# A change to a kernel

A Trainium2 kernel in raw Bass. Each change is traced through the code before it is run; then its result is given, and at the end why.

## The inputs

From the reference program:

~~~python
kernel_name = 'mk_adj_preln_d2_adj_r2_3d5ef0'
~~~

The reference program's inputs, by name, type and shape:

~~~text
x: float32 [3327, 256]
adj: float32 [3327, 3327]
L0_gnn_W_sa: float32 [256, 256]
L0_gnn_a_sa: float32 [1, 512]
L0_gnn_W_gcnb: float32 [256, 256]
L0_gnn_b_gcnb: float32 [256]
L0_gnn_Wa: float32 [1, 512]
L0_gnn_ba: float32 [1]
L0_gnn_Wb: float32 [1, 512]
L0_gnn_bb: float32 [1]
L1_gnn_W_stack: float32 [2, 256, 512]
~~~

## The kernel

This version passes the check below. Parts that the changes do not touch are left out, as marked.

~~~python
from contextlib import ExitStack
import concourse.bass as bass
from concourse import mybir
F32 = mybir.dt.float32
F32R = mybir.dt.float32r
U8 = mybir.dt.uint8
ALU = mybir.AluOpType
ACT = mybir.ActivationFunctionType
AX = mybir.AxisListType.X
P = 128
N = 3327
T = (N + P - 1) // P
NP = T * P
D = 256
K = D // P
PAIRS = T // 2
LAYERS = 2
SLOPE = 0.01
EPS_LN = 1e-5
EPS_DEN = 1e-5
GX = D + 2
HX = D + 4
WC = GX + HX + 2
UNITS = T // 2
PART_J = [(0, 16), (16, T)]
C = 512
CHUNKS = (N + C - 1) // C
WIDTH = [C] * (CHUNKS - 1) + [NP - C * (CHUNKS - 1)]
REAL = [C] * (CHUNKS - 1) + [N - C * (CHUNKS - 1)]
BODY = 2 * CHUNKS
WHT_STORES = ((PAIRS + 1) // 2, PAIRS // 2)
LEAD = 14
def ring(slots, last=()):
    def build(steps):
        whole = (steps - len(last)) if last else steps
        return [i % slots for i in range(whole)] + list(last)
    return build
def before(slots, i):
    n = len(slots)
    j = i - 1
    while slots[j % n] != slots[i]:
        j -= 1
    return j
STAGE = ring(6, [3])(UNITS)
WORK1 = ring(5)(UNITS)
HALF1 = ring(3, [1])(UNITS)
SBANK = ring(5)(BODY)
TBANK = ring(2)(BODY)
WORK2 = ring(5)(BODY)
HALF2 = ring(3)(BODY)
ORDER = "S0 W5 T0 S1 W6 T1 S2 S3 T2 W0 S4 T3 W1 S5 T4 W2 S6 T5 W3 T6 W4".split()
EVACUATE = {0: (1,), 1: (2, 3), 2: (4,), 3: (5,), 4: (6,)}
def two_graph_blocks(nc, xt, adjt, wx, rows, wst, out):
    ctx = ExitStack()
    with ctx:
        def sb(name, shape, dt):
            return ctx.enter_context(nc.sbuf_tensor(name, shape, dt))
        def sem(name):
            return ctx.enter_context(nc.semaphore(name))
        adj8_d = nc.dram_tensor("adj8_scratch", [PAIRS, P, T, 2 * P], U8).ap()
        whT_d = nc.dram_tensor("whT_scratch", [T, P, 2 * K * P], F32).ap()
        x1_d = nc.dram_tensor("x1_scratch", [T, P, D], F32).ap()
        X = sb("X", [P, T, D], F32)
        RA = sb("RA", [P, T, 516], F32R)
        RB = sb("RB", [P, T * 516], F32R)
        G = RB[:, :].rearrange("p (t c) -> p t c", t=T)
        WsT = RB[:, 0:2 * K * NP].rearrange("p (s k n) -> p s k n", s=2, k=K)
        ROW = sb("ROW", [P, 2, NP], F32)
        SLB = ROW[:, 0, :]
        STG = ROW[:, 1, 0:6 * C].rearrange("p (s c) -> p s c", s=6)
        WRAW0 = ROW[:, 1, 0:2 * WC].rearrange("p (k c) -> p k c", k=K)
        AROW = ROW[:, 1, 2 * WC:2 * WC + 2 * D]
        WRAW1 = ROW[:, 0, 0:K * 2 * D].rearrange("p (k c) -> p k c", k=K)
        AF = sb("AF", [P, 5, C], F32)
        HN = AF[:, 0, :].rearrange("p (h c) -> p h c", h=2)
        FR = sb("FR", [P, 9, C], F32R)
        AH, AL, RR = 0, 3, 6
        HT = [FR[:, 2 * b:2 * b + 2, :].rearrange("p s (k n) -> p s k n", k=K) for b in range(2)]
        WHS = [FR[:, 4 + 2 * b:6 + 2 * b, :].rearrange("p h (s d n) -> p h s d n", s=2, d=K) for b in range(2)]
        WSL = FR[:, 8, :].rearrange("p (s k c) -> p s k c", s=2, k=K)
        A8 = sb("A8", [P, T, 2 * P], U8)
        WX = sb("WX", [P, 2, K, WC], F32R)
        PEB = sb("PEB", [P, 2, GX], F32)
        PAB = sb("PAB", [P, 2, GX], F32)
        BIAS = sb("BIAS", [P, GX], F32)
        IDN = sb("IDN", [P, P], F32)
        MV = sb("MV", [P, T, 2], F32)
        BN = sb("BN", [P, 2, 6], F32)
        LNT = sb("LNT", [P, 6, T], F32)
        RSTD, NMR = LNT[:, 4, :], LNT[:, 5, :]
        XA = sb("XA", [P, T, 2], F32)
        SR = sb("SR", [P, T], F32)
        COL = sb("COL", [P, 48], F32)
        WV = COL[:, 0:4].rearrange("p (s k) -> p s k", s=2)
        ZZ = COL[:, 4:8].rearrange("p (h c) -> p h c", h=2)
        SG = COL[:, 8:12].rearrange("p (h c) -> p h c", h=2)
        DN = COL[:, 12:14]
        CA = COL[:, 14:16]
        MX = COL[:, 16:16 + CHUNKS]
        SM = COL[:, 24:40].rearrange("p (h c) -> p h c", h=2)
        NMX = COL[:, 40:42]
        DEN = COL[:, 42:43]
        RIN = COL[:, 43:44]
        AG = COL[:, 44:48].rearrange("p (h c) -> p h c", h=2)
        PS = ctx.enter_context(nc.psum_tensor("PS", [P, 8, C], F32))
        x_in = [sem(f"x_in{i}") for i in range(2)]
        w_in = sem("w_in")
        const_in = sem("const_in")
        ident0 = sem("ident0")
        ident = sem("ident")
        stat = sem("stat")
        stat2 = sem("stat2")
        stat3 = sem("stat3")
        wv_step = sem("wv_step")
        w_ready = sem("w_ready")
        ln_in = sem("ln_in")
        ln_sqrt = sem("ln_sqrt")
        ln_step = sem("ln_step")
        ln_done = sem("ln_done")
        ones_set = sem("ones_set")
        hn_done = sem("hn_done")
# ... lines 122 to 140 left out
        lo_done = sem("lo_done")
# ... lines 142 to 151 left out
        x1_stored = sem("x1_stored")
        x_ready = sem("x_ready")
# ... lines 154 to 176 left out
        p_done = sem("p_done")
        t_done = sem("t_done")
        m_done = sem("m_done")
        ahi_done = sem("ahi_done")
        alo_done = sem("alo_done")
        av_done = sem("av_done")
        sum_step = sem("sum_step")
        rin_done = sem("rin_done")
        right_done = sem("right_done")
        o_read = sem("o_read")
        res_done = sem("res_done")
        x1_back = [sem(f"x1_back{i}") for i in range(2)]
        out_ready = sem("out_ready")
        out_stored = sem("out_stored")
        block = ctx.enter_context(nc.Block())
        stage_uses = [STAGE.count(s) for s in range(6)]
        def staged(pr, u):
            return pr * (16 * stage_uses[STAGE[u]]) + 16 * (STAGE[:u].count(STAGE[u]) + 1)
        @block.sync
        def _(sp):
            for b in range(2):
                sp.sem_inc(whT_stored[b], 16)
            sp.dma_start(BIAS[:, :], rows[:, 2 * D:2 * D + GX]).then_inc(const_in, 16)
            sp.dma_start(AROW, rows[:, 0:2 * D]).then_inc(w_in, 16)
            sp.dma_start(WRAW0[:, :, 0:GX + D + 2], wx).then_inc(w_in, 16)
            half = 14
            sp.dma_start(X[:, 0:half, :], xt[:, 0:half, :]).then_inc(x_in[0], 16)
            sp.dma_start(X[:, half:T, :], xt[:, half:T, :]).then_inc(x_in[1], 16)
            sp.wait_ge(w_ready, 2)
            def load_unit(pr, u, first):
                b, n = before(STAGE, u), STAGE[:u].count(STAGE[u])
                if not (first and n == 0):
                    read = sp.to_reg(pr * UNITS + (LEAD + b + 1))
                    stored = sp.to_reg(pr * (16 * stage_uses[STAGE[u]]) + 16 * n)
                    sp.wait_ge(w_ready, 2)
                    sp.wait_ge(adjr_done, read)
                    sp.wait_ge(masked, read)
                    sp.wait_ge(bytes_out[STAGE[u]], stored)
                sp.dma_start(STG[:, STAGE[u], :],
                             adjt[bass.ds(pr, 1), :, 2 * u:2 * u + 2, :].rearrange("o p j i -> p (o j i)"))\
                    .then_inc(stage_full[STAGE[u]], 16)
# ... lines 218 to 225 left out
            def store_whT(layer, pr, b):
                reached = sp.to_reg(layer * PAIRS + pr + (1 + LEAD))
                sp.wait_ge(w_ready, 2)
                sp.wait_ge(wtlo_done, reached)
                sp.dma_start(whT_d[bass.ds(2 * pr, 2), :, :].rearrange("t p f -> p t f"),
                             FR[:, 4 + 2 * b:6 + 2 * b, :].bitcast(F32)).then_inc(whT_stored[b], 16)
            with sp.Fori(0, LAYERS) as layer:
                reached = sp.to_reg(layer * (PAIRS * BODY) + (LEAD - CHUNKS))
                sp.wait_ge(w_ready, 2)
                sp.wait_ge(t_done, reached)
                sp.dma_start(WRAW1, wst[bass.ds(layer, 1), :, :, :].rearrange("o p k c -> p (o k) c"))\
                  .then_inc(w1_in, 16)
# ... lines 238 to 245 left out
                with sp.Fori(0, PAIRS) as pr:
                    for h in range(2):
                        reached = sp.to_reg(layer * (PAIRS * BODY) + pr * BODY + (LEAD + CHUNKS * (h - 1)))
                        sp.wait_ge(w_ready, 2)
                        sp.wait_ge(sc_done, reached)
                        sp.dma_start(FR[:, RR + h, :].bitcast(F32),
                                     whT_d[bass.ds(2 * pr + h, 1), :, :].rearrange("o p f -> p (o f)"))\
                          .then_inc(whT_full[h], 16)
                    for g, (j0, j1) in enumerate(PART_J):
                        reached = sp.to_reg(layer * (PAIRS * BODY) + pr * BODY
                                            + (LEAD - CHUNKS + (j1 * P + C - 1) // C))
                        sp.wait_ge(w_ready, 2)
                        sp.wait_ge(m_done, reached)
                        sp.dma_start(A8[:, j0:j1, :],
                                     adj8_d[bass.ds(pr, 1), :, j0:j1, :].rearrange("o p j i -> p (o j) i"))\
                          .then_inc(adj8_full[g], 16)
            sp.wait_ge(t_done, LEAD + LAYERS * PAIRS * BODY)
            back = ROW[:, :, :].rearrange("p h (t d) -> p (h t) d", d=D)
            for i, (t0, t1) in enumerate(((0, PAIRS), (PAIRS, T))):
                sp.dma_start(back[:, t0:t1, :], x1_d[t0:t1, :, :].rearrange("t p d -> p t d"))\
                  .then_inc(x1_back[i], 16)
            full = T - 1
            sp.wait_ge(out_ready, 1)
            sp.dma_start(out[0:PAIRS * P, :].rearrange("(t p) d -> p t d", p=P), X[:, 0:PAIRS, :])\
              .then_inc(out_stored, 16)
            sp.wait_ge(out_ready, 2)
            sp.dma_start(out[PAIRS * P:full * P, :].rearrange("(t p) d -> p t d", p=P), X[:, PAIRS:full, :])\
              .then_inc(out_stored, 16)
            sp.dma_start(out[full * P:N, :], X[0:N - full * P, full, :]).then_inc(out_stored, 16)
            sp.wait_ge(out_stored, 48)
            sp.wait_ge(x1_stored, 16 * PAIRS)
        @block.gpsimd
        def _(pool):
            pool.sem_inc(alo_done, LEAD)
            nc.gpsimd.memset(IDN[:, :], 0.0).then_inc(ident0, 1)
            nc.gpsimd.memset(RA[:, :, D:D + 1].bitcast(F32), 1.0).then_inc(ones_set, 1)
            nc.gpsimd.memset(RA[:, :, D + 1:D + 2].bitcast(F32), 0.0).then_inc(ones_set, 1)
            pool.wait_ge(ident0, 1)
            nc.gpsimd.affine_select(out=IDN[:, :], in_=IDN[:, :], compare_op=ALU.not_equal, fill=1.0,
                                    base=0, pattern=[[-1, P]], channel_multiplier=1).then_inc(ident, 1)
            pool.wait_ge(slb_done, PAIRS + LEAD)
            pool.wait_ge(h2lo_done, T + LEAD)
            pool.wait_ge(htlo_done, PAIRS)
            with pool.Fori(0, PAIRS) as pr:
                for u in range(UNITS):
                    s = WORK1[u]
                    reached = pool.to_reg(pr * UNITS + (LEAD + before(WORK1, u) + 1))
                    pool.wait_ge(ident, 1)
                    pool.wait_ge(lo_done, reached)
                    nc.gpsimd.tensor_tensor(
                        AF[:, s, :].rearrange("p (j i) -> p j i", j=2),
                        SLB[:, bass.ds(pr * 256, 256)].unsqueeze(1).broadcast_to([P, 2, 256]),
                        SR[:, 2 * u:2 * u + 2].unsqueeze(2).broadcast_to([P, 2, 256]),
                        ALU.add).then_inc(s_done, 1)
                    landed = pool.to_reg(staged(pr, u))
                    pool.wait_ge(ident, 1)
                    pool.wait_ge(stage_full[STAGE[u]], landed)
                    pool.wait_ge(ident, 1)
                    pool.dma_start(adj8_d[bass.ds(pr, 1), :, 2 * u:2 * u + 2, :].rearrange("o p j i -> p (o j i)"),
                                   STG[:, STAGE[u], :]).then_inc(bytes_out[STAGE[u]], 16)
            with pool.Fori(0, LAYERS) as layer:
                with pool.Fori(0, PAIRS) as pr:
                    pool.wait_ge(x_ready, layer * T + pr * 2 + 2)
                    pool.wait_ge(tp1_done, layer * PAIRS + pr + LEAD)
                    reached = pool.to_reg(layer * (PAIRS * BODY) + LEAD)
                    pool.wait_ge(ident, 1)
                    pool.wait_ge(av_done, reached)
                    nc.gpsimd.tensor_copy(HN, X[:, bass.ds(2 * pr, 2), :]).then_inc(hn1_done, 1)
                with pool.Fori(0, PAIRS) as pr:
                    for c in range(BODY):
                        w = WIDTH[c % CHUNKS]
                        pool.wait_ge(ahi_done, layer * (PAIRS * BODY) + pr * BODY + (c + 1))
                        nc.gpsimd.tensor_tensor(FR[:, AL + HALF2[c], 0:w], AF[:, WORK2[c], 0:w],
                                                FR[:, AH + HALF2[c], 0:w].bitcast(F32), ALU.subtract)\
                          .then_inc(alo_done, 1)
        @block.scalar
        def _(act):
            for s in (slb_done, adjr_done, e_copied):
                act.sem_inc(s, LEAD)
            act.wait_ge(ln_in, 1)
            nc.scalar.activation(LNT[:, 1, :], LNT[:, 0, :], ACT.Sqrt).then_inc(ln_sqrt, 1)
            def normalise(pr):
                act.wait_ge(tp_done, pr + LEAD)
                for h in range(2):
                    last = nc.scalar.activation(HN[:, h, :], X[:, bass.ds(2 * pr + h, 1), :].squeeze(1),
                                                ACT.Relu, scale=RSTD[:, bass.ds(2 * pr + h, 1)],
                                                bias=NMR[:, bass.ds(2 * pr + h, 1)])
                last.then_inc(hn_done, 1)
            def transposed_high(pr, b):
                act.wait_ge(tp_done, pr + 1 + LEAD)
                if not isinstance(pr, int):
                    act.wait_ge(h2_mm, pr * 2 - 2 + LEAD)
                nc.scalar.activation(HT[b][:, 0, :, :], PS[:, 4, :].rearrange("p (k n) -> p k n", k=K),
                                     ACT.Copy).then_inc(hthi_done, 1)
            def outputs_high(pr):
                act.wait_ge(sl_mm, pr + 1)
                nc.scalar.activation(SLB[:, bass.ds(pr * 256, 256)], PS[:, 5, 0:256], ACT.Copy)\
                  .then_inc(slb_done, 1)
                for h in range(2):
                    act.wait_ge(g_mm, pr * 2 + (h + 1))
                    nc.scalar.activation(G[:, bass.ds(2 * pr + h, 1), 0:GX].squeeze(1),
                                         PS[:, h, 0:GX], ACT.Copy).then_inc(ghi_done, 1)
                for h in range(2):
                    act.wait_ge(h2_mm, pr * 2 + (h + 1) + LEAD)
                    nc.scalar.activation(RA[:, bass.ds(2 * pr + h, 1), 0:D].squeeze(1),
                                         PS[:, 2 + h, 0:D], ACT.Copy).then_inc(h2hi_done, 1)
            act.wait_ge(ln_done, 1)
            normalise(0)
            transposed_high(0, 0)
# ... lines 355 to 361 left out
            def exp1(pr, u):
                q, i = u // UNITS, u % UNITS
                s = AF[:, WORK1[i], :]
                act.wait_ge(lr_done, pr * UNITS + (u + 1))
                nc.scalar.activation(s, s, ACT.Exp, scale=-1.0).then_inc(e_done, 1)
            def high1(pr, u):
                q, i = u // UNITS, u % UNITS
                free = LEAD + q * UNITS + before(HALF1, i) + 1
                act.wait_ge(mm_done, pr * UNITS + free)
                act.wait_ge(stage_full[STAGE[i]], staged(pr + q, i))
                nc.scalar.activation(FR[:, RR + HALF1[i], :], STG[:, STAGE[i], :], ACT.Copy)\
                  .then_inc(adjr_done, 1)
                act.wait_ge(masked, pr * UNITS + (LEAD + u + 1))
                nc.scalar.activation(FR[:, AH + HALF1[i], :], AF[:, WORK1[i], :], ACT.Copy).then_inc(hi_done, 1)
            def post_copy(pr):
                for h in range(2):
                    if h == 0:
                        act.wait_ge(first_done, pr + 1)
                    else:
                        act.wait_ge(mm_done, pr * UNITS + (LEAD + UNITS))
                    nc.scalar.activation(PEB[:, h, :], PS[:, h, 0:GX], ACT.Copy).then_inc(e_copied, 1)
            def post_gates(pr):
                act.wait_ge(z_ready, pr + 1)
                nc.scalar.activation(SG, ZZ, ACT.Tanh, scale=0.5).then_inc(sg_ready, 1)
            def post_sigmoid(pr):
                act.wait_ge(v_ready, pr + 1)
                nc.scalar.activation(PEB[:, :, 0:D], PEB[:, :, 0:D], ACT.Tanh, scale=0.5).then_inc(th_ready, 1)
            def post_store(pr):
                act.wait_ge(x1_ready, pr + 1)
                act.dma_start(x1_d[bass.ds(2 * pr, 2), :, :].rearrange("t p d -> p t d"),
                              X[:, bass.ds(2 * pr, 2), :]).then_inc(x1_stored, 16)
            def units_act(pr, post, more):
                for u in range(UNITS):
                    if u + 2 < UNITS or more:
                        exp1(pr, u + 2)
                    if u + 1 < UNITS or more:
                        high1(pr, u + 1)
                    if post and u == 0:
                        post_copy(pr - 1)
                    if post and u == 1:
                        post_gates(pr - 1)
                    if post and u == 3:
                        post_sigmoid(pr - 1)
                    if post and u == 6:
                        post_store(pr - 1)
            exp1(0, 0)
            exp1(0, 1)
            high1(0, 0)
            units_act(0, False, True)
            with act.Fori(1, PAIRS - 1) as pr:
                units_act(pr, True, True)
            units_act(PAIRS - 1, True, False)
            post_copy(PAIRS - 1)
            post_gates(PAIRS - 1)
            post_sigmoid(PAIRS - 1)
            post_store(PAIRS - 1)
            act.wait_ge(ln_in, 2)
            nc.scalar.activation(LNT[:, 1, :], LNT[:, 0, :], ACT.Sqrt).then_inc(ln_sqrt, 1)
            act.wait_ge(ln_done, 2)
            act.wait_ge(x1_stored, 16 * PAIRS)
            with act.Fori(0, PAIRS) as pr:
                for h in range(2):
                    x = X[:, bass.ds(2 * pr + h, 1), :].squeeze(1)
                    nc.scalar.activation(x, x, ACT.Relu, scale=RSTD[:, bass.ds(2 * pr + h, 1)],
                                         bias=NMR[:, bass.ds(2 * pr + h, 1)]).then_inc(x_ready, 1)
            def transposed_high2(base, pr, b):
                act.wait_ge(tp1_done, base + (pr + 1) + LEAD)
                if not isinstance(pr, int):
                    act.wait_ge(wh_mm, base + (pr - 1) + LEAD)
                nc.scalar.activation(HT[b][:, 0, :, :], PS[:, 7, :].rearrange("p (k n) -> p k n", k=K),
                                     ACT.Copy).then_inc(hthi1_done, 1)
# ... lines 433 to 446 left out
            def exps(tile, h, parts):
                if parts[0] == 0:
                    act.wait_ge(max_done, tile + 1)
                for c in parts:
                    r = ROW[:, h, c * C:c * C + REAL[c]]
                    nc.scalar.activation(r, r, ACT.Exp, bias=NMX[:, h:h + 1], accum_out=SM[:, h, c:c + 1])\
                      .then_inc(p_done, 1)
            def high2(chunks, c):
                w, s = WIDTH[c % CHUNKS], HALF2[c]
                act.wait_ge(m_done, chunks + (LEAD + c + 1))
                act.wait_ge(av_done, chunks + (LEAD + before(HALF2, c) + 1))
                nc.scalar.activation(FR[:, AH + s, 0:w], AF[:, WORK2[c], 0:w], ACT.Copy).then_inc(ahi_done, 1)
            def right_part(chunks, tile, h):
                act.wait_ge(av_done, chunks + (LEAD + CHUNKS * (h + 1)))
                act.wait_ge(rin_done, tile + (h + 1))
                nc.scalar.activation(PEB[:, h % 2, 0:D], PS[:, 7, D:2 * D], ACT.Copy, scale=RIN)\
                  .then_inc(right_done, 1)
            def steps_act(chunks, tile, first, last):
                for h in range(2):
                    for k in range(CHUNKS):
                        high2(chunks, h * CHUNKS + k)
                        if k == 0 and not (first and h == 0):
                            right_part(chunks, tile, h - 1)
                        if k >= CHUNKS - 3 and not (last and h == 1):
                            exps(tile + (h + 1), 1 - h, ((0, 1), (2, 3), (4, 5, 6))[k - (CHUNKS - 3)])
            with act.Fori(0, LAYERS) as layer:
                base = layer * PAIRS
                act.wait_ge(av_done, layer * (PAIRS * BODY) + LEAD)
                transposed_high2(base, 0, 0)
                with act.Fori(0, (PAIRS - 1) // 2) as half:
# ... lines 477 to 489 left out
        def _(dve):
# ... lines 491 to 494 left out
            for side in range(2):
                nc.vector.tensor_tensor(PEB[:, :, 0:D] if side == 0 else PAB[:, :, 0:D],
                                        WRAW0[:, :, GX:GX + D],
                                        AROW[:, side * D:(side + 1) * D].unsqueeze(1).broadcast_to([P, K, D]),
                                        ALU.mult).then_inc(wv_step, 1)
            dve.wait_ge(wv_step, 2)
            nc.vector.reduce_sum(WV[:, 0, :], PEB[:, :, 0:D], AX).then_inc(wv_step, 1)
            nc.vector.reduce_sum(WV[:, 1, :], PAB[:, :, 0:D], AX).then_inc(wv_step, 1)
            dve.wait_ge(wv_step, 4)
            nc.vector.tensor_copy(WRAW0[:, :, GX + D + 2:GX + D + 3], WV[:, 1, :].unsqueeze(2)).then_inc(wv_step, 1)
# ... lines 505 to 512 left out
            nc.vector.tensor_tensor(WX[:, 1, :, :], WRAW0, WX[:, 0, :, :].bitcast(F32), ALU.subtract)\
              .then_inc(w_ready, 1)
            def statistics(pr, count):
                for h in range(2):
                    last = nc.vector.bn_stats(BN[:, h, :], X[:, bass.ds(2 * pr + h, 1), :].squeeze(1))
                last.then_inc(stat, 1)
                reached = dve.to_reg(count + 1)
                dve.wait_ge(w_ready, 2)
                dve.wait_ge(stat, reached)
                for h in range(2):
                    last = nc.vector.bn_aggr(AG[:, h, :], BN[:, h, :])
                last.then_inc(stat2, 1)
                dve.wait_ge(stat2, count + 1)
                nc.vector.tensor_copy(MV[:, bass.ds(2 * pr, 2), :], AG).then_inc(stat3, 1)
                reached = dve.to_reg(count + 1)
                dve.wait_ge(w_ready, 2)
                dve.wait_ge(stat3, reached)
            def scales(n):
                v, sq, r, t = (LNT[:, i, :] for i in range(4))
                step = n * 6
                nc.vector.tensor_scalar(v, MV[:, :, 1], EPS_LN, None, ALU.add).then_inc(ln_in, 1)
                dve.wait_ge(ln_sqrt, n + 1)
                nc.vector.reciprocal(r, sq).then_inc(ln_step, 1)
                dve.wait_ge(ln_step, step + 1)
                nc.vector.tensor_tensor(t, v, r, ALU.mult).then_inc(ln_step, 1)
                dve.wait_ge(ln_step, step + 2)
                nc.vector.tensor_tensor(t, t, sq, ALU.add).then_inc(ln_step, 1)
                dve.wait_ge(ln_step, step + 3)
                nc.vector.tensor_scalar(t, t, 0.5, None, ALU.mult).then_inc(ln_step, 1)
                dve.wait_ge(ln_step, step + 4)
                nc.vector.reciprocal(RSTD, t).then_inc(ln_step, 1)
                dve.wait_ge(ln_step, step + 5)
                nc.vector.tensor_tensor(NMR, MV[:, :, 0], RSTD, ALU.mult).then_inc(ln_step, 1)
                dve.wait_ge(ln_step, step + 6)
                nc.vector.tensor_scalar(NMR, NMR, -1.0, None, ALU.mult).then_inc(ln_done, 1)
            dve.wait_ge(x_in[0], 16)
            with dve.Fori(0, 7) as pr:
                statistics(pr, pr)
            dve.wait_ge(x_in[1], 16)
            with dve.Fori(7, PAIRS) as pr:
                statistics(pr, pr)
            scales(0)
            def transposed_low(pr, b):
                dve.wait_ge(hthi_done, pr + 1)
                nc.vector.tensor_tensor(HT[b][:, 1, :, :], PS[:, 4, :].rearrange("p (k n) -> p k n", k=K),
                                        HT[b][:, 0, :, :].bitcast(F32), ALU.subtract).then_inc(htlo_done, 1)
            def outputs_low(pr):
                for h in range(2):
                    g = G[:, bass.ds(2 * pr + h, 1), :].squeeze(1)
                    dve.wait_ge(ghi_done, pr * 2 + (h + 1))
                    nc.vector.tensor_tensor(g[:, GX:2 * GX], PS[:, h, 0:GX], g[:, 0:GX].bitcast(F32),
                                            ALU.subtract).then_inc(glo_done, 1)
                for h in range(2):
                    ra = RA[:, bass.ds(2 * pr + h, 1), :].squeeze(1)
                    dve.wait_ge(h2hi_done, pr * 2 + (h + 1))
                    nc.vector.tensor_copy(XA[:, bass.ds(2 * pr + h, 1), :].squeeze(1), PS[:, 2 + h, D:D + 2])
# ... lines 569 to 578 left out
            def leaky1(pr, u):
                s = AF[:, WORK1[u % UNITS], :]
                dve.wait_ge(s_done, pr * UNITS + (u + 1))
                nc.vector.scalar_tensor_tensor(s, s, SLOPE, s, ALU.mult, ALU.max).then_inc(lr_done, 1)
            def mask1(pr, u):
                q, i = u // UNITS, u % UNITS
                s = AF[:, WORK1[i], :]
                dve.wait_ge(e_done, pr * UNITS + (u + 1))
                dve.wait_ge(stage_full[STAGE[i]], staged(pr + q, i))
                nc.vector.tensor_tensor(s, s, STG[:, STAGE[i], :], ALU.mult).then_inc(masked, 1)
            def low1(pr, u):
                dve.wait_ge(hi_done, pr * UNITS + (u + 1))
                nc.vector.tensor_tensor(FR[:, AL + HALF1[u], :], AF[:, WORK1[u], :],
                                        FR[:, AH + HALF1[u], :].bitcast(F32), ALU.subtract).then_inc(lo_done, 1)
            def post_bias(pr):
                for h in range(2):
                    if h == 0:
                        dve.wait_ge(first_done, pr + 1)
                    else:
                        dve.wait_ge(mm_done, pr * UNITS + (LEAD + UNITS))
                    nc.vector.tensor_tensor(PAB[:, h, :], PS[:, 2 + h, 0:GX], BIAS[:, :], ALU.add)\
                      .then_inc(a_copied, 1)
                dve.wait_ge(a_copied, pr * 2 + (LEAD + 2))
                dve.wait_ge(e_copied, pr * 2 + (LEAD + 2))
                nc.vector.tensor_tensor(ZZ, PAB[:, :, D:GX], XA[:, bass.ds(2 * pr, 2), :], ALU.add)\
                  .then_inc(z_ready, 1)
                nc.vector.tensor_scalar(DN, PEB[:, :, D], EPS_DEN, None, ALU.add).then_inc(post1, 1)
            def post_mix(pr):
                dve.wait_ge(post1, pr * 6 + 1)
                nc.vector.reciprocal(DN, DN).then_inc(post1, 1)
                dve.wait_ge(sg_ready, pr + 1)
                nc.vector.tensor_scalar(SG, SG, 0.5, 0.5, ALU.mult, ALU.add).then_inc(post1, 1)
                dve.wait_ge(post1, pr * 6 + 3)
                nc.vector.tensor_tensor(CA, SG[:, :, 0], DN, ALU.mult).then_inc(post1, 1)
                for h in range(2):
                    last = nc.vector.tensor_scalar(PAB[:, h, 0:D], PAB[:, h, 0:D], SG[:, h, 1:2], None, ALU.mult)
                last.then_inc(post1, 1)
                dve.wait_ge(post1, pr * 6 + 5)
                for h in range(2):
                    last = nc.vector.scalar_tensor_tensor(PEB[:, h, 0:D], PEB[:, h, 0:D], CA[:, h:h + 1],
                                                          PAB[:, h, 0:D], ALU.mult, ALU.add)
                last.then_inc(v_ready, 1)
            def post_x1(pr):
                x = X[:, bass.ds(2 * pr, 2), :]
                dve.wait_ge(th_ready, pr + 1)
                nc.vector.scalar_tensor_tensor(x, PEB[:, :, 0:D], 0.5, x, ALU.mult, ALU.add).then_inc(post1, 1)
                dve.wait_ge(post1, pr * 6 + 6)
                nc.vector.tensor_scalar(x, x, 0.5, None, ALU.add).then_inc(x1_ready, 1)
                reached = dve.to_reg(pr + 1)
                dve.wait_ge(w_ready, 2)
                dve.wait_ge(x1_ready, reached)
                statistics(pr, PAIRS + pr)
            def units_dve(pr, post, more):
                for u in range(UNITS):
                    if u + 2 < UNITS or more:
                        leaky1(pr, u + 2)
                    if u + 1 < UNITS or more:
                        mask1(pr, u + 1)
                    low1(pr, u)
                    if post and u == 0:
                        post_bias(pr - 1)
                    if post and u == 2:
                        post_mix(pr - 1)
                    if post and u == 4:
                        post_x1(pr - 1)
            leaky1(0, 0)
            leaky1(0, 1)
            mask1(0, 0)
            units_dve(0, False, True)
            with dve.Fori(1, PAIRS - 1) as pr:
                units_dve(pr, True, True)
            units_dve(PAIRS - 1, True, False)
            post_bias(PAIRS - 1)
            post_mix(PAIRS - 1)
            post_x1(PAIRS - 1)
            scales(1)
            nc.vector.memset(ROW[:, :, N:NP], 0.0).then_inc(pad_zero, 1)
            def transposed_low2(base, pr, b):
                dve.wait_ge(hthi1_done, base + (pr + 1))
                nc.vector.tensor_tensor(HT[b][:, 1, :, :], PS[:, 7, :].rearrange("p (k n) -> p k n", k=K),
                                        HT[b][:, 0, :, :].bitcast(F32), ALU.subtract).then_inc(htlo1_done, 1)
            def outputs_low2(base, pr, b):
# ... lines 661 to 676 left out
            def evacuate(chunks, tile, c):
                h, k = c // CHUNKS, c % CHUNKS
                if k == 0:
                    dve.wait_ge(t_done, chunks + (LEAD + (h - 1) * CHUNKS))
                dve.wait_ge(sc_done, chunks + (LEAD + c + 1))
                nc.vector.tensor_scalar(ROW[:, h % 2, k * C:k * C + REAL[k]], PS[:, SBANK[c % BODY], 0:REAL[k]],
                                        1.0, None, ALU.mult, ALU.max, accum_out=MX[:, k:k + 1])\
                  .then_inc(ev_done, 1)
            def maximum(chunks, tile, h):
                dve.wait_ge(ev_done, chunks + (LEAD + (h + 1) * CHUNKS))
                nc.vector.reduce_max(NMX[:, h % 2:h % 2 + 1], MX, AX, negate=True).then_inc(max_done, 1)
                reached = dve.to_reg(tile + (h + 1))
                dve.wait_ge(w_ready, 2)
                dve.wait_ge(max_done, reached)
            def mask2(chunks, tile, c):
                h, k = c // CHUNKS, c % CHUNKS
                w = WIDTH[k]
                dve.wait_ge(t_done, chunks + (LEAD + c + 1))
                if h == 0 and k * (C // P) in (PART_J[0][0], PART_J[1][0]):
                    dve.wait_ge(adj8_full[int(k > 0)], (tile + 2) * 8)
                dve.wait_ge(alo_done, chunks + (LEAD + before(WORK2, c) + 1))
                j0, j1 = k * (C // P), k * (C // P) + w // P
                nc.vector.tensor_tensor(AF[:, WORK2[c], 0:w].rearrange("p (j i) -> p j i", i=P),
                                        PS[:, 5 + TBANK[c], 0:w].rearrange("p (j i) -> p j i", i=P),
                                        A8[:, j0:j1, h * P:(h + 1) * P], ALU.mult).then_inc(m_done, 1)
            def row_sum(chunks, tile, h):
                dve.wait_ge(p_done, chunks + (h + 1) * CHUNKS)
                nc.vector.reduce_sum(DEN, SM[:, h % 2, 0:CHUNKS], AX).then_inc(sum_step, 1)
                dve.wait_ge(sum_step, tile + (h + 1))
                nc.vector.reciprocal(RIN, DEN).then_inc(rin_done, 1)
            def sums_out(tile, h):
                dve.wait_ge(right_done, tile + (h + 1))
                nc.vector.scalar_tensor_tensor(PAB[:, h % 2, 0:D], PS[:, 7, 0:D], RIN, PEB[:, h % 2, 0:D],
                                               ALU.mult, ALU.add).then_inc(o_read, 1)
            def residual(tile, h, x):
                dve.wait_ge(o_read, tile + (h + 1) + LEAD)
                nc.vector.tensor_tensor(PAB[:, h % 2, 0:D], PAB[:, h % 2, 0:D], x, ALU.add).then_inc(res_done, 1)
                dve.wait_ge(res_done, tile + (h + 1))
                nc.vector.scalar_tensor_tensor(x, PAB[:, h % 2, 0:D], SLOPE, PAB[:, h % 2, 0:D], ALU.mult, ALU.max)\
                  .then_inc(x_ready, 1)
            def steps_dve(chunks, tile, pr, first, last):
                for h in range(2):
# ... lines 719 to 736 left out
            with dve.Fori(0, LAYERS) as layer:
# ... lines 738 to 749 left out
                outputs_low2(base, PAIRS - 1, 0)
                chunks0, tile0 = layer * (PAIRS * BODY), layer * T
                for k in range(CHUNKS):
                    evacuate(chunks0, tile0, k)
                maximum(chunks0, tile0, 0)
                steps_dve(chunks0, tile0, 0, True, False)
                with dve.Fori(1, PAIRS - 1) as pr:
                    steps_dve(chunks0 + pr * BODY, tile0 + pr * 2, pr, False, False)
                steps_dve(chunks0 + (PAIRS - 1) * BODY, tile0 + (T - 2), PAIRS - 1, False, True)
                row_sum(chunks0 + (PAIRS - 1) * BODY, tile0 + (T - 2), 1)
                sums_out(tile0 + (T - 2), 1)
                residual(tile0 + (T - 2), 1, X[:, T - 1, :])
            back = ROW[:, :, :].rearrange("p h (t d) -> p (h t) d", d=D)
            dve.wait_ge(x_ready, (LAYERS + 1) * T)
            for i, (t0, t1) in enumerate(((0, PAIRS), (PAIRS, T))):
                dve.wait_ge(x1_back[i], 16)
                nc.vector.tensor_tensor(X[:, t0:t1, :], X[:, t0:t1, :], back[:, t0:t1, :], ALU.add)\
                  .then_inc(out_ready, 1)
        @block.tensor
        def _(pe):
            for s in (tp_done, h2_mm, mm_done, tp1_done, wh_mm, sc_done, t_done, av_done):
                pe.sem_inc(s, LEAD)
            def product3(out, stationary, moving, n0=None):
                passes = [(0, 0), (0, 1), (1, 0)]
                for k in range(K):
                    for i, (a, b) in enumerate(passes):
                        last = nc.tensor.matmul(out, stationary(a, k), moving(b, k),
                                                start=(k == 0 and i == 0), stop=(k == K - 1 and i == 2))
                return last
            def transpose_pair(bank):
                for k in range(K):
                    for h in range(2):
                        last = nc.tensor.transpose(PS[:, bank, (2 * k + h) * P:(2 * k + h + 1) * P],
                                                   HN[:, h, k * P:(k + 1) * P], IDN[:, :])
                return last
            def transpose0(pr):
                pe.wait_ge(hn_done, pr + 1)
                transpose_pair(4).then_inc(tp_done, 1)
            def products0(pr, b):
                pe.wait_ge(slb_done, pr + LEAD)
                product3(PS[:, 5, 0:256], lambda a, k: WSL[:, a, k, :], lambda c, k: HT[b][:, c, k, :])\
                    .then_inc(sl_mm, 1)
                for h in range(2):
                    pe.wait_ge(glo_done, pr * 2 + LEAD)
                    product3(PS[:, h, 0:GX], lambda a, k: HT[b][:, a, k, h * P:(h + 1) * P],
                             lambda c, k: WX[:, c, k, 0:GX]).then_inc(g_mm, 1)
                for h in range(2):
                    pe.wait_ge(h2lo_done, pr * 2 + LEAD)
                    product3(PS[:, 2 + h, 0:HX], lambda a, k: HT[b][:, a, k, h * P:(h + 1) * P],
                             lambda c, k: WX[:, c, k, GX:GX + HX]).then_inc(h2_mm, 1)
# ... lines 800 to 813 left out
            with pe.Fori(0, PAIRS) as pr:
                for u in range(UNITS):
                    s = HALF1[u]
                    pe.wait_ge(adjr_done, pr * UNITS + (LEAD + u + 1))
                    pe.wait_ge(lo_done, pr * UNITS + (LEAD + u + 1))
                    for h in range(2):
                        if u == 0:
# ... lines 821 to 837 left out
            def transpose2(base, pr):
                pe.wait_ge(hn1_done, base + (pr + 1))
                transpose_pair(7).then_inc(tp1_done, 1)
# ... lines 841 to 859 left out
            def scores(chunks, tile, c):
                h, k = c // CHUNKS % 2, c % CHUNKS
                if k == 0:
                    pe.wait_ge(whT_full[h], (tile + (c // CHUNKS - h) + 2) * 8)
                pe.wait_ge(ev_done, chunks + (LEAD + c - c % BODY + before(SBANK, c % BODY) + 1))
                wht = FR[:, RR + h, :].rearrange("p (s d n) -> p s d n", s=2, d=K)
                product3(PS[:, SBANK[c % BODY], 0:WIDTH[k]], lambda a, d: wht[:, a, d, :],
                         lambda b, d: WsT[:, b, d, k * C:k * C + WIDTH[k]]).then_inc(sc_done, 1)
            def transposes(chunks, c):
                h, k = c // CHUNKS, c % CHUNKS
                pe.wait_ge(p_done, chunks + (c + 1))
                pe.wait_ge(m_done, chunks + (LEAD + before(TBANK, c) + 1))
                for b in range(WIDTH[k] // P):
                    last = nc.tensor.transpose(PS[:, 5 + TBANK[c], b * P:(b + 1) * P],
                                               ROW[:, h, k * C + b * P:k * C + (b + 1) * P], IDN[:, :])
                last.then_inc(t_done, 1)
            def weigh(chunks, tile, c):
                h, k, i = c // CHUNKS, c % CHUNKS, c % BODY
                pe.wait_ge(alo_done, chunks + (LEAD + c + 1))
                if k == 0:
                    pe.wait_ge(o_read, tile + h + LEAD)
                blocks = WIDTH[k] // P
                for b in range(blocks):
                    j = k * (C // P) + b
                    hi, lo = (FR[:, r + HALF2[i], b * P:(b + 1) * P] for r in (AH, AL))
                    nc.tensor.matmul(PS[:, 7, :], hi, RA[:, j, 0:2 * D], start=(j == 0), stop=False)
                    last = nc.tensor.matmul(PS[:, 7, 0:D], lo, RA[:, j, 0:D], start=False, stop=(j == T - 1))
                last.then_inc(av_done, 1)
            def steps_pe(chunks, tile, first, last):
                for h in range(2):
                    for step in ORDER:
                        kind, k = step[0], int(step[1])
                        if kind == "S" and not (last and h == 1):
                            scores(chunks, tile, (h + 1) * CHUNKS + k)
                        if kind == "T":
                            transposes(chunks, h * CHUNKS + k)
                        if kind == "W" and k < CHUNKS - 2:
                            weigh(chunks, tile, h * CHUNKS + k)
                        if kind == "W" and k >= CHUNKS - 2 and not (first and h == 0):
                            weigh(chunks, tile, (h - 1) * CHUNKS + k)
# ... lines 900 to 925 left out
def kernel(x, adj, L0_gnn_W_sa, L0_gnn_a_sa, L0_gnn_W_gcnb, L0_gnn_b_gcnb, L0_gnn_Wa, L0_gnn_ba,
# ... lines 927 to 931 left out
    xt = np.zeros((NP, D), x.dtype)
    xt[:N] = x
    xt = np.ascontiguousarray(xt.reshape(T, P, D).transpose(1, 0, 2))
# ... lines 935 to 947 left out
    args = [nc.dram_tensor(n, a.shape, mybir.dt.from_np(a.dtype), kind="ExternalInput").ap()
            for n, a in arrays.items()]
    out = nc.dram_tensor("out", (N, D), F32, kind="ExternalOutput").ap()
# ... lines 951 to 954 left out
~~~

## The check

Each version is built for the chip and then run in the instruction-level simulator with its race detector on. The run must end, and the outputs must be finite and agree with the reference within bounds. A version can fail by a data race, a semaphore race, a deadlock, NaN or inf, wrong values, a read of memory that it has not written, or a refusal by the build. The simulator fills memory that was never written with NaN and refuses most reads of bytes that still belong to an earlier tile.

## Change 1, to the kernel above

~~~diff
--- before.py
+++ after.py
@@ -21,6 +21,7 @@
 GX = D + 2
 HX = D + 4
 WC = GX + HX + 2
+X_PARTS = [(0, 8), (8, 16), (16, 22), (22, T)]
 UNITS = T // 2
 PART_J = [(0, 16), (16, T)]
 C = 512
@@ -29,6 +30,7 @@
 REAL = [C] * (CHUNKS - 1) + [N - C * (CHUNKS - 1)]
 BODY = 2 * CHUNKS
 WHT_STORES = ((PAIRS + 1) // 2, PAIRS // 2)
+BACK = [(0, 7), (7, PAIRS), (PAIRS, PAIRS + 7), (PAIRS + 7, T)]
 LEAD = 14
 def ring(slots, last=()):
     def build(steps):
@@ -103,11 +105,12 @@
         RIN = COL[:, 43:44]
         AG = COL[:, 44:48].rearrange("p (h c) -> p h c", h=2)
         PS = ctx.enter_context(nc.psum_tensor("PS", [P, 8, C], F32))
-        x_in = [sem(f"x_in{i}") for i in range(2)]
+        x_in = [sem(f"x_in{i}") for i in range(len(X_PARTS))]
         w_in = sem("w_in")
         const_in = sem("const_in")
         ident0 = sem("ident0")
         ident = sem("ident")
+        stat0 = sem("stat0")
         stat = sem("stat")
         stat2 = sem("stat2")
         stat3 = sem("stat3")
@@ -185,8 +188,9 @@
         right_done = sem("right_done")
         o_read = sem("o_read")
         res_done = sem("res_done")
-        x1_back = [sem(f"x1_back{i}") for i in range(2)]
-        out_ready = sem("out_ready")
+        x1_back = [sem(f"x1_back{i}") for i in range(len(BACK))]
+        early_out = sem("early_out")
+        late_out = sem("late_out")
         out_stored = sem("out_stored")
         block = ctx.enter_context(nc.Block())
         stage_uses = [STAGE.count(s) for s in range(6)]
@@ -199,9 +203,8 @@
             sp.dma_start(BIAS[:, :], rows[:, 2 * D:2 * D + GX]).then_inc(const_in, 16)
             sp.dma_start(AROW, rows[:, 0:2 * D]).then_inc(w_in, 16)
             sp.dma_start(WRAW0[:, :, 0:GX + D + 2], wx).then_inc(w_in, 16)
-            half = 14
-            sp.dma_start(X[:, 0:half, :], xt[:, 0:half, :]).then_inc(x_in[0], 16)
-            sp.dma_start(X[:, half:T, :], xt[:, half:T, :]).then_inc(x_in[1], 16)
+            for i, (t0, t1) in enumerate(X_PARTS):
+                sp.dma_start(X[:, t0:t1, :], xt[:, t0:t1, :]).then_inc(x_in[i], 16)
             sp.wait_ge(w_ready, 2)
             def load_unit(pr, u, first):
                 b, n = before(STAGE, u), STAGE[:u].count(STAGE[u])
@@ -259,20 +262,20 @@
                         sp.dma_start(A8[:, j0:j1, :],
                                      adj8_d[bass.ds(pr, 1), :, j0:j1, :].rearrange("o p j i -> p (o j) i"))\
                           .then_inc(adj8_full[g], 16)
-            sp.wait_ge(t_done, LEAD + LAYERS * PAIRS * BODY)
             back = ROW[:, :, :].rearrange("p h (t d) -> p (h t) d", d=D)
-            for i, (t0, t1) in enumerate(((0, PAIRS), (PAIRS, T))):
+            for i, (t0, t1) in enumerate(BACK):
+                chunks = -(-t1 * D // C) if t1 <= PAIRS else CHUNKS + -(-(t1 - PAIRS) * D // C)
+                sp.wait_ge(t_done, LEAD + LAYERS * PAIRS * BODY - BODY + chunks)
                 sp.dma_start(back[:, t0:t1, :], x1_d[t0:t1, :, :].rearrange("t p d -> p t d"))\
                   .then_inc(x1_back[i], 16)
             full = T - 1
-            sp.wait_ge(out_ready, 1)
-            sp.dma_start(out[0:PAIRS * P, :].rearrange("(t p) d -> p t d", p=P), X[:, 0:PAIRS, :])\
-              .then_inc(out_stored, 16)
-            sp.wait_ge(out_ready, 2)
-            sp.dma_start(out[PAIRS * P:full * P, :].rearrange("(t p) d -> p t d", p=P), X[:, PAIRS:full, :])\
-              .then_inc(out_stored, 16)
+            for i, (t0, t1) in enumerate(BACK):
+                t1 = min(t1, full)
+                sp.wait_ge((early_out, late_out)[i // 2], i % 2 + 1)
+                sp.dma_start(out[t0 * P:t1 * P, :].rearrange("(t p) d -> p t d", p=P), X[:, t0:t1, :])\
+                  .then_inc(out_stored, 16)
             sp.dma_start(out[full * P:N, :], X[0:N - full * P, full, :]).then_inc(out_stored, 16)
-            sp.wait_ge(out_stored, 48)
+            sp.wait_ge(out_stored, 16 * len(BACK) + 16)
             sp.wait_ge(x1_stored, 16 * PAIRS)
         @block.gpsimd
         def _(pool):
@@ -303,6 +306,7 @@
                     pool.wait_ge(ident, 1)
                     pool.dma_start(adj8_d[bass.ds(pr, 1), :, 2 * u:2 * u + 2, :].rearrange("o p j i -> p (o j i)"),
                                    STG[:, STAGE[u], :]).then_inc(bytes_out[STAGE[u]], 16)
+            pool.wait_ge(lo_done, PAIRS * UNITS + LEAD)
             with pool.Fori(0, LAYERS) as layer:
                 with pool.Fori(0, PAIRS) as pr:
                     pool.wait_ge(x_ready, layer * T + pr * 2 + 2)
@@ -318,6 +322,12 @@
                         nc.gpsimd.tensor_tensor(FR[:, AL + HALF2[c], 0:w], AF[:, WORK2[c], 0:w],
                                                 FR[:, AH + HALF2[c], 0:w].bitcast(F32), ALU.subtract)\
                           .then_inc(alo_done, 1)
+            back = ROW[:, :, :].rearrange("p h (t d) -> p (h t) d", d=D)
+            for i, (t0, t1) in enumerate(BACK[:2]):
+                pool.wait_ge(x_ready, LAYERS * T + t1)
+                pool.wait_ge(x1_back[i], 16)
+                nc.gpsimd.tensor_tensor(X[:, t0:t1, :], X[:, t0:t1, :], back[:, t0:t1, :], ALU.add)\
+                  .then_inc(early_out, 1)
         @block.scalar
         def _(act):
             for s in (slb_done, adjr_done, e_copied):
@@ -390,7 +400,14 @@
                 act.wait_ge(x1_ready, pr + 1)
                 act.dma_start(x1_d[bass.ds(2 * pr, 2), :, :].rearrange("t p d -> p t d"),
                               X[:, bass.ds(2 * pr, 2), :]).then_inc(x1_stored, 16)
-            def units_act(pr, post, more):
+            def roots(n, t0, t1):
+                act.wait_ge(ln_in, n + 1)
+                nc.scalar.activation(LNT[:, 1, t0:t1], LNT[:, 0, t0:t1], ACT.Sqrt).then_inc(ln_sqrt, 1)
+            def normalise2(pr):
+                for t in (2 * pr, 2 * pr + 1):
+                    nc.scalar.activation(X[:, t, :], X[:, t, :], ACT.Relu, scale=RSTD[:, t:t + 1],
+                                         bias=NMR[:, t:t + 1]).then_inc(x_ready, 1)
+            def units_act(pr, post, more, final=False):
                 for u in range(UNITS):
                     if u + 2 < UNITS or more:
                         exp1(pr, u + 2)
@@ -404,26 +421,34 @@
                         post_sigmoid(pr - 1)
                     if post and u == 6:
                         post_store(pr - 1)
+                    if final and u == 6:
+                        roots(1, 0, T - 2)
+                    if final and u == 8:
+                        act.wait_ge(ln_done, 2)
+                        act.wait_ge(x1_stored, 16 * (PAIRS - 1))
+                    if final and u >= 8:
+                        normalise2(u - 8)
             exp1(0, 0)
             exp1(0, 1)
             high1(0, 0)
             units_act(0, False, True)
             with act.Fori(1, PAIRS - 1) as pr:
                 units_act(pr, True, True)
-            units_act(PAIRS - 1, True, False)
+            units_act(PAIRS - 1, True, False, True)
             post_copy(PAIRS - 1)
+            normalise2(5)
+            normalise2(6)
             post_gates(PAIRS - 1)
+            normalise2(7)
+            normalise2(8)
             post_sigmoid(PAIRS - 1)
+            for pr in range(9, PAIRS - 1):
+                normalise2(pr)
             post_store(PAIRS - 1)
-            act.wait_ge(ln_in, 2)
-            nc.scalar.activation(LNT[:, 1, :], LNT[:, 0, :], ACT.Sqrt).then_inc(ln_sqrt, 1)
-            act.wait_ge(ln_done, 2)
+            roots(2, T - 2, T)
+            act.wait_ge(ln_done, 3)
             act.wait_ge(x1_stored, 16 * PAIRS)
-            with act.Fori(0, PAIRS) as pr:
-                for h in range(2):
-                    x = X[:, bass.ds(2 * pr + h, 1), :].squeeze(1)
-                    nc.scalar.activation(x, x, ACT.Relu, scale=RSTD[:, bass.ds(2 * pr + h, 1)],
-                                         bias=NMR[:, bass.ds(2 * pr + h, 1)]).then_inc(x_ready, 1)
+            normalise2(PAIRS - 1)
             def transposed_high2(base, pr, b):
                 act.wait_ge(tp1_done, base + (pr + 1) + LEAD)
                 if not isinstance(pr, int):
@@ -527,10 +552,17 @@
                 reached = dve.to_reg(count + 1)
                 dve.wait_ge(w_ready, 2)
                 dve.wait_ge(stat3, reached)
-            def scales(n):
-                v, sq, r, t = (LNT[:, i, :] for i in range(4))
+            def aggregate(i):
+                dve.wait_ge(stat0, min(2 * i + 2, 2 * len(X_PARTS) - 1) if i else 2)
+                for t in range(*X_PARTS[i]):
+                    last = nc.vector.bn_aggr(MV[:, t, :], bn0[:, t, :])
+                last.then_inc(stat0, 1)
+            def variances(n, t0, t1):
+                nc.vector.tensor_scalar(LNT[:, 0, t0:t1], MV[:, t0:t1, 1], EPS_LN, None, ALU.add)\
+                  .then_inc(ln_in, 1)
+            def scales(n, t0, t1):
+                v, sq, r, t, rstd, nmr = (LNT[:, i, t0:t1] for i in range(6))
                 step = n * 6
-                nc.vector.tensor_scalar(v, MV[:, :, 1], EPS_LN, None, ALU.add).then_inc(ln_in, 1)
                 dve.wait_ge(ln_sqrt, n + 1)
                 nc.vector.reciprocal(r, sq).then_inc(ln_step, 1)
                 dve.wait_ge(ln_step, step + 1)
@@ -540,18 +572,23 @@
                 dve.wait_ge(ln_step, step + 3)
                 nc.vector.tensor_scalar(t, t, 0.5, None, ALU.mult).then_inc(ln_step, 1)
                 dve.wait_ge(ln_step, step + 4)
-                nc.vector.reciprocal(RSTD, t).then_inc(ln_step, 1)
+                nc.vector.reciprocal(rstd, t).then_inc(ln_step, 1)
                 dve.wait_ge(ln_step, step + 5)
-                nc.vector.tensor_tensor(NMR, MV[:, :, 0], RSTD, ALU.mult).then_inc(ln_step, 1)
+                nc.vector.tensor_tensor(nmr, MV[:, t0:t1, 0], rstd, ALU.mult).then_inc(ln_step, 1)
                 dve.wait_ge(ln_step, step + 6)
-                nc.vector.tensor_scalar(NMR, NMR, -1.0, None, ALU.mult).then_inc(ln_done, 1)
-            dve.wait_ge(x_in[0], 16)
-            with dve.Fori(0, 7) as pr:
-                statistics(pr, pr)
-            dve.wait_ge(x_in[1], 16)
-            with dve.Fori(7, PAIRS) as pr:
-                statistics(pr, pr)
-            scales(0)
+                nc.vector.tensor_scalar(nmr, nmr, -1.0, None, ALU.mult).then_inc(ln_done, 1)
+            bn0 = PAB[:, :, :].rearrange("p h c -> p (h c)")[:, 0:6 * T].rearrange("p (t c) -> p t c", t=T)
+            for i, (t0, t1) in enumerate(X_PARTS):
+                dve.wait_ge(x_in[i], 16)
+                for t in range(t0, t1):
+                    last = nc.vector.bn_stats(bn0[:, t, :], X[:, t, :])
+                last.then_inc(stat0, 1)
+                if i > 0:
+                    aggregate(i - 1)
+            aggregate(len(X_PARTS) - 1)
+            dve.wait_ge(stat0, 2 * len(X_PARTS))
+            variances(0, 0, T)
+            scales(0, 0, T)
             def transposed_low(pr, b):
                 dve.wait_ge(hthi_done, pr + 1)
                 nc.vector.tensor_tensor(HT[b][:, 1, :, :], PS[:, 4, :].rearrange("p (k n) -> p k n", k=K),
@@ -628,7 +665,7 @@
                 dve.wait_ge(w_ready, 2)
                 dve.wait_ge(x1_ready, reached)
                 statistics(pr, PAIRS + pr)
-            def units_dve(pr, post, more):
+            def units_dve(pr, post, more, final=False):
                 for u in range(UNITS):
                     if u + 2 < UNITS or more:
                         leaky1(pr, u + 2)
@@ -641,17 +678,22 @@
                         post_mix(pr - 1)
                     if post and u == 4:
                         post_x1(pr - 1)
+                    if final and u == 5:
+                        variances(1, 0, T - 2)
+                    if final and u == 7:
+                        scales(1, 0, T - 2)
             leaky1(0, 0)
             leaky1(0, 1)
             mask1(0, 0)
             units_dve(0, False, True)
             with dve.Fori(1, PAIRS - 1) as pr:
                 units_dve(pr, True, True)
-            units_dve(PAIRS - 1, True, False)
+            units_dve(PAIRS - 1, True, False, True)
             post_bias(PAIRS - 1)
             post_mix(PAIRS - 1)
             post_x1(PAIRS - 1)
-            scales(1)
+            variances(2, T - 2, T)
+            scales(2, T - 2, T)
             nc.vector.memset(ROW[:, :, N:NP], 0.0).then_inc(pad_zero, 1)
             def transposed_low2(base, pr, b):
                 dve.wait_ge(hthi1_done, base + (pr + 1))
@@ -760,11 +802,11 @@
                 sums_out(tile0 + (T - 2), 1)
                 residual(tile0 + (T - 2), 1, X[:, T - 1, :])
             back = ROW[:, :, :].rearrange("p h (t d) -> p (h t) d", d=D)
-            dve.wait_ge(x_ready, (LAYERS + 1) * T)
-            for i, (t0, t1) in enumerate(((0, PAIRS), (PAIRS, T))):
-                dve.wait_ge(x1_back[i], 16)
+            for i, (t0, t1) in enumerate(BACK[2:]):
+                dve.wait_ge(x_ready, LAYERS * T + t1)
+                dve.wait_ge(x1_back[2 + i], 16)
                 nc.vector.tensor_tensor(X[:, t0:t1, :], X[:, t0:t1, :], back[:, t0:t1, :], ALU.add)\
-                  .then_inc(out_ready, 1)
+                  .then_inc(late_out, 1)
         @block.tensor
         def _(pe):
             for s in (tp_done, h2_mm, mm_done, tp1_done, wh_mm, sc_done, t_done, av_done):
~~~

### Trace

1. The hunks, in order.
 - Constants: `X_PARTS` (tiles 0-8, 8-16, 16-22, 22-26) and `BACK` (0-7, 7-13, 13-20, 20-26).
 - Semaphores: `x_in` and `x1_back` become four each. `stat0`, `early_out` and `late_out` are new, and `out_ready` goes.
 - SP: four input loads, four read-backs, each gated by its own `t_done` count, five output stores.
 - Pool: a wait on `lo_done`, and two adds into `X` from ROW at the end.
 - ACT: `roots`, `normalise2`, and `units_act(..., final)`. The layer-norm of x1 is spread over the last pair.
 - DVE: `aggregate`, `variances` and `scales` with tile ranges. The initial statistics go through `bn0` in PAB, and the two `statistics` loops are removed.
 - DVE: `units_dve(..., final)`, and the last adds cover `BACK[2:]` only.

2. Constants by hand: N = 3327, T = 26, NP = 3328, PAIRS = UNITS = 13, CHUNKS = 7, BODY = 14, LEAD = 14. The input ranges of `X_PARTS` tile 0..26 without a gap, and each load has its own semaphore with one increment of 16. DVE waits `x_in[i]` before it reads that range, so the loads hold.

3. The counts of `stat0`. Part 0 stats give 1 and part 1 stats give 2. `aggregate(0)` waits 2 and gives 3. Part 2 gives 4. `aggregate(1)` waits min(4, 7) = 4 and gives 5. Part 3 gives 6. `aggregate(2)` waits 6 and gives 7. `aggregate(3)` waits min(8, 7) = 7 and gives 8. The closing wait is `2 * len(X_PARTS)` = 8. Every increment comes from DVE, whose queue the Trainium skill calls strict FIFO, and each wait stands behind the stats it needs. The sequence runs through.

4. Does `bn0` collide with the other use of PAB? It takes 6 * 26 = 156 of 516 columns. PAB was the product buffer for the `WV` sums, last read by `reduce_sum(WV[:, 1, :], PAB...)`, which gives `wv_step` 4, and `dve.wait_ge(wv_step, 4)` follows before any `bn_stats`. The next writer is `post_bias`, on the same engine, long after the wait for `stat0` 8. No overlap. `bn_aggr` writes `MV[:, t, :]` directly, two values per tile, and all 26 tiles are covered before `variances(0, 0, T)`.

5. `scales(0, 0, T)`: `ln_in` 1 comes from `variances`, the unchanged ACT square root waits `ln_in` 1 and gives `ln_sqrt` 1, and the steps run `ln_step` 1 to 6 and then `ln_done` 1. `normalise(0)` starts after that. The first phase proceeds as before.

6. The removed loops go with which waits? They were `with dve.Fori(0, 7) as pr: statistics(pr, pr)` and `with dve.Fori(7, PAIRS) as pr: statistics(pr, pr)`. Each trip did `last.then_inc(stat, 1)`, then one increment of `stat2` and one of `stat3`. Thirteen trips left all three at 13. The replacement increments only `stat0`. The function `statistics` itself is kept, with `reached = dve.to_reg(count + 1)` and `dve.wait_ge(stat, reached)`.

7. Who still calls it? `post_x1` ends with `statistics(pr, PAIRS + pr)`, a context line of the diff and therefore unchanged. In the passing version, pr = 0 had count = 13: `stat` went from 13 to 14 and the wait was for 14. That agreed exactly. In the new version, pr = 0 brings `stat` from 0 to 1 and the wait is still for 14. `stat2` and `stat3` come after that wait.

8. Could another increment lift `stat` by 13? The printed increment of `stat` is only `last.then_inc(stat, 1)` in `statistics`. The printed `sem_inc` lists of ACT, PE and Pool hold `slb_done`, `adjr_done`, `e_copied`, `tp_done`, `h2_mm`, `mm_done`, `tp1_done`, `wh_mm`, `sc_done`, `t_done`, `av_done`, `alo_done`. The head of the DVE block (lines 491 to 494) is left out, so its list is not shown. The waits in `statistics` use `count + 1` without LEAD, whereas waits on semaphores pre-incremented by LEAD carry LEAD, for example `a_copied` with `LEAD + 2`. A lead of 14 on `stat` would also have made the old wait for 1 idle, leaving `bn_aggr` unordered after `bn_stats`; the Trainium skill says the DRAIN after each VectorE op does not make a same-engine read-after-write safe. The diff does not touch those lines. Nothing printed supplies the missing 13.

9. When is it met? `units_dve(1, True, True)`, u = 4, calls `post_x1(0)`. DVE stops at `wait_ge(stat, 14)`. It is the only engine that could raise `stat`, and its next increment lies behind that wait. ACT then runs out of `lr_done` and `masked`, PE out of `lo_done`, and Pool stalls on `lo_done`; SP stalls on `masked`. No engine escapes.

10. The later hunks, briefly. `variances(1, 0, 24)` at u = 5 follows `post_x1(11)` at u = 4, so `MV` of tiles 0 to 23 would be there. `roots(1, ...)` waits `ln_in` 2; `normalise2` covers pairs 0-4, 5-6, 7-8, 9-11 and 12, each once, 26 `x_ready` increments. The wait `x1_stored` for 16 * 12 = 192 follows the twelfth store, with the thirteenth not yet issued, so it means all twelve.

11. The end. Read-back 0 needs 7 * 256 / 512, rounded up to 4 chunks of the last pair, and part 2 needs 7 + 4 = 11; ROW columns match those chunks. `x_ready` of `LAYERS * T + t1` counts 26 from `normalise2` plus 26 from layer 0 plus t1 of layer 1. The stores raise `out_stored` to 5 * 16 = 80, the awaited 16 * 4 + 16. Pool's adds take SBUF operands only, as its lack of PSUM access demands. These parts show no earlier fault.

12. Weighing: steps 3 to 5 leave the phase before pair 1 intact, so nothing forestalls step 9. The stall there is the same on every schedule, because the count falls short by 13 and no other engine adds to it. The only reserve is the unseen DVE lines of step 8. The forecast is a hang in pair 1 of the first graph phase, with DVE at `wait_ge(stat, 14)` while `stat` stands at 1.

Verdict before the run: it deadlocks (chance of passing: 4 in 100).

### Result

The version deadlocked.

~~~text
DeadlockException: Deadlock detected!
simulate(): machine quiescent with 44 timeline(s) still parked — deadlock:
  core 0 I-1155: parked on SemWait { wait: SyncWait { sync_type: semaphore, id: 144, ant_name: Some("lr_done"), wait_mode: sem_ge_reg, wait_value: None, wait_reg: Some("Activation_tmp_1152") }, receive_overhead_ns: 8 }
  core 0 I-2361: parked on SemWait { wait: SyncWait { sync_type: semaphore, id: 109, ant_name: Some("stat"), wait_mode: sem_ge_reg, wait_value: None, wait_reg: Some("DVE_tmp_2357") }, receive_overhead_ns: 7 }
  core 0 I-285: parked on SemWait { wait: SyncWait { sync_type: semaphore, id: 147, ant_name: Some("adjr_done"), wait_mode: sem_ge_reg, wait_value: None, wait_reg: Some("SP_tmp_278") }, receive_overhead_ns: 0 }
  core 0 I-3612: parked on SemWait { wait: SyncWait { sync_type: semaphore, id: 149, ant_name: Some("lo_done"), wait_mode: sem_ge_reg, wait_value: None, wait_reg: Some("PE_tmp_3608") }, receive_overhead_ns: 29 }
[cut]
~~~

## Trying a fix

Steps 6, 7 and 9 found this fault. The message parks I-2361 on `stat` in a DVE register, with `lr_done`, `adjr_done` and `lo_done` parked behind it. The argument `PAIRS + pr` still counts the 13 removed trips, so it must become `pr` for all three statistics semaphores.

~~~diff
--- before.py
+++ after.py
@@ -665,5 +665,5 @@
                 dve.wait_ge(w_ready, 2)
                 dve.wait_ge(x1_ready, reached)
-                statistics(pr, PAIRS + pr)
+                statistics(pr, pr)
             def units_dve(pr, post, more, final=False):
                 for u in range(UNITS):
~~~

With count = pr, each call raises `stat`, `stat2` and `stat3` to pr + 1, exactly what its waits ask, for pr 0 to 12. No lead is involved and the order inside `statistics` is kept. The risk lies in code the hang kept from running: the split layer-norm in the last pair, the early read-backs and Pool's final adds. Their counts and ranges agree on paper, so a pass is expected, short of a race involving left-out lines. Chance of passing: 85 in 100.

The patched version passed the check.

The pass bears out the one-line cause; the run was in the simulator, and the patched version was not run on a chip. The patch cures the fault: each wait in `statistics` still stands behind its producer, and no order is added or overlap given up. Raising `stat`, `stat2` and `stat3` by `PAIRS` at the start would also restore the counts. The split layer-norm and early read-backs passed together; no run tested either hunk alone.

## Why change 1 failed

A `wait_ge` on a running count may ask only for increments that the program still makes and that do not themselves lie behind that wait. The rule comes from the code: before the change, the 13 trips of the two initial loops supplied the offset `PAIRS` and so protected the later calls. A chip would hang too: the Trainium skill's page on debugging hangs names unsatisfiable semaphore waits as a cause. Not run on a chip.

The trace in hindsight. The forecast was right. Step 7 decided it, on the count of step 6.

Step 9 is false in two details. "SP stalls on `masked`": I-285 is parked on `adjr_done`, which `load_unit` awaits before `masked`. "ACT then runs out of `lr_done` and `masked`": I-1155 is parked on `lr_done` alone. Before `post_x1(0)`, DVE had issued `leaky1` for unit 6 and `mask1` for unit 5, so the next `exp1`, for unit 7, stops first.

Step 8 left lines 491 to 494 of the kernel open; the parked wait on `stat` shows that they do not supply the missing 13. The patched version's pass agrees with the checks of steps 3, 4, 10 and 11 in the simulator.

To carry over. When a change removes or replaces a loop that increments a semaphore, recount every remaining wait on each semaphore that loop raised, including offsets passed as arguments by callers the diff leaves untouched.
